# A change to a kernel

A Trainium2 kernel in raw Bass. Each change is traced through the code before it is run; then its result is given, and at the end why.

## The inputs

From the reference program:

~~~python
kernel_name = 'mk_dlrm_tower_d1_rec_r8_74e773'
~~~

The reference program's inputs, by name, type and shape:

~~~text
dense_ctx: float32 [2048, 16]
ids: int32 [2048, 32]
tbl_0: float32 [125000, 64]
tbl_1: float32 [1000, 64]
tbl_2: float32 [1250, 64]
tbl_3: float32 [1000, 64]
tbl_4: float32 [12500, 64]
tbl_5: float32 [12500, 64]
tbl_6: float32 [12500, 64]
tbl_7: float32 [125000, 64]
tbl_8: float32 [12500, 64]
tbl_9: float32 [12500, 64]
tbl_10: float32 [12500, 64]
tbl_11: float32 [1000, 64]
tbl_12: float32 [1250, 64]
tbl_13: float32 [1250, 64]
tbl_14: float32 [12500, 64]
tbl_15: float32 [1250, 64]
tbl_16: float32 [1250, 64]
tbl_17: float32 [1000, 64]
tbl_18: float32 [1250, 64]
tbl_19: float32 [1000, 64]
tbl_20: float32 [1250, 64]
tbl_21: float32 [1000, 64]
tbl_22: float32 [1000, 64]
tbl_23: float32 [12500, 64]
tbl_24: float32 [1000, 64]
tbl_25: float32 [12500, 64]
tbl_26: float32 [1250, 64]
tbl_27: float32 [1000, 64]
tbl_28: float32 [1000, 64]
tbl_29: float32 [1250, 64]
tbl_30: float32 [1250, 64]
tbl_31: float32 [1000, 64]
W_top1: float32 [512, 512]
b_top1: float32 [512]
W_top2: float32 [512, 256]
b_top2: float32 [256]
W_top3: float32 [256, 1]
L0_rec_kernel: float32 [64, 496, 64]
~~~

## The kernel

This version passes the check below.

~~~python
from contextlib import ExitStack
import numpy as np
import concourse.bass as bass
from concourse import mybir
BATCH = 2048
FIELDS = 32
EMBED = 64
DENSE = 16
HID1 = 512
HID2 = 256
P = 128
PARTS = [512, 768, 768]
WIDE = max(PARTS)
BANK = 512
SLOT = 2 * BANK
STEPS = FIELDS - 1
PAIRS = FIELDS // 2
STAGES = 5
PAIR_SLOTS = PAIRS + 2
FEEDS = 3
AHEAD = 1
PRODUCT_COLS = 8 * WIDE
PREP_AHEAD = 4
MLP_FROM, MLP_PER_STEP, TURN_AT, SPLIT_AT = 2, 2, 1, 4
GROUP = 4
K_COLS = FIELDS * EMBED
PREP = 1024
F32 = mybir.dt.float32
F32R = mybir.dt.float32r
I32 = mybir.dt.int32
ALU = mybir.AluOpType
ACTF = mybir.ActivationFunctionType
PART_AT = [sum(PARTS[:n]) for n in range(len(PARTS))]
CHUNKS = [-(-w // BANK) for w in PARTS]
CHUNK = [w // c for w, c in zip(PARTS, CHUNKS)]
BLOCKS = [w // P for w in PARTS]
PER_BANK = [BANK // w for w in CHUNK]
BUNDLE = [2 * b // c for b, c in zip(PER_BANK, CHUNKS)]
RING = [PRODUCT_COLS // w // GROUP * GROUP for w in PARTS]
assert sum(PARTS) == BATCH and max(CHUNKS) <= 2
def tiles_of(j):
    return (j + 1) // 2
def tiles_until(j):
    return sum(tiles_of(s) for s in range(1, j + 1))
TILES = tiles_until(STEPS)
SUM_ROWS = TILES * 2
KTILES = SUM_ROWS // P
KTILE = TILES // KTILES
GROUPS = TILES // GROUP
PREPS = TILES * P // (2 * PREP)
assert SUM_ROWS == HID1 and SUM_ROWS % P == 0
def tile_number(n, j, p):
    return n * TILES + tiles_until(j - 1) + p
def pair_number(n, p):
    return n * PAIRS + p
def sums_until(n, g, c):
    return GROUPS * sum(CHUNKS[:n]) + g * CHUNKS[n] + c + 1
def pair_index(i, j):
    return i * (FIELDS - 1) - i * (i - 1) // 2 + (j - i - 1)
def sum_row(t):
    return t // KTILE, 32 * (t % GROUP) + 2 * (t % KTILE // GROUP)
def rows_of_top1():
    rows, spare = np.zeros(SUM_ROWS, np.int64), []
    for j in range(1, FIELDS):
        for p in range(tiles_of(j)):
            q, at = sum_row(tile_number(0, j, p))
            for s in range(2):
                if 2 * p + s < j:
                    rows[P * q + at + s] = pair_index(2 * p + s, j)
                else:
                    rows[P * q + at + s] = FIELDS * (FIELDS - 1) // 2 + len(spare)
                    spare.append(P * q + at + s)
    assert len(spare) == DENSE
    return rows, spare
def k_at(j):
    return P * tiles_until(j - 1)
def k_cols(j):
    return P * tiles_of(j)
def bundles_of(n, j):
    bundles, p = [], 0
    while p < tiles_of(j):
        size = 1
        while (size < BUNDLE[n] and p + size < tiles_of(j)
               and (tiles_until(j - 1) + p + size) % RING[n]
               and pair_number(n, p + size) % PAIR_SLOTS):
            size += 1
        bundles.append((p, size))
        p += size
    return bundles
def make_plan():
    steps = [(n, j) for n in range(len(PARTS)) for j in range(1, FIELDS)]
    def pair_for(s):
        if s < len(steps):
            n, j = steps[s]
            if j == 1 or j % 2 == 0:
                return n, j // 2
    plan, preps = [], [("prep", m) for m in range(PREPS)]
    plan += preps[:2]
    preps = preps[2:]
    for s in range(AHEAD + 1):
        if pair_for(s):
            plan += [("turn", *pair_for(s)), ("split", *pair_for(s))]
        if s < AHEAD:
            plan.append(("feed", *steps[s]))
    plan += [("load", *steps[s]) for s in range(FEEDS - 1)]
    waiting = []
    for n in range(len(PARTS)):
        sums = [(g, c) for g in range(GROUPS) for c in range(CHUNKS[n])]
        def sum_next():
            g, c = sums.pop(0)
            plan.append(("sum", n, g, c))
            if (g + 1) * GROUP % KTILE == 0:
                q = (g + 1) * GROUP // KTILE - 1
                plan.append(("z", n, q, c))
                if c == CHUNKS[n] - 1:
                    plan.append(("dense", n, q))
        starts = []
        for j in range(1, FIELDS):
            s = n * STEPS + j - 1
            if s + FEEDS - 1 < len(steps):
                plan.append(("load", *steps[s + FEEDS - 1]))
            if s + AHEAD < len(steps):
                plan.append(("feed", *steps[s + AHEAD]))
            while preps and k_at(min(j + PREP_AHEAD + 1, FIELDS)) > preps[0][1] * 2 * PREP:
                plan.append(preps.pop(0))
            if j >= MLP_FROM:
                for _ in range(MLP_PER_STEP):
                    if waiting:
                        plan.append(waiting.pop(0))
            bundles = bundles_of(n, j)
            last = len(bundles) - 1
            turned = pair_for(s + AHEAD + 1)
            for k, (p, size) in enumerate(bundles):
                starts.append(tiles_until(j - 1) + p)
                plan.append(("tile", n, j, p, size))
                while sums and len(starts) >= 4 and GROUP * (sums[0][0] + 1) <= starts[-2 - 2 * sums[0][1]]:
                    sum_next()
                if turned and k == min(TURN_AT, last):
                    plan.append(("turn", *turned))
                if turned and k == min(SPLIT_AT, last):
                    plan.append(("split", *turned))
        while sums:
            sum_next()
        for c in range(CHUNKS[n]):
            waiting += [("mlp", n, c, 1, m) for m in range(HID1 // P)]
            waiting += [("mlp", n, c, 2, m) for m in range(HID2 // P)]
            waiting += [("mlp", n, c, 3, 0)]
    return plan + waiting
PLAN = make_plan()
UNITS = [x[1:] for x in PLAN if x[0] == "mlp"]
SLOTTED = [x for x in PLAN if x[0] in ("tile", "mlp")]
SLOT_OF = {x: k for k, x in enumerate(SLOTTED)}
KEPT = [x[1:] for x in PLAN if x[0] == "z"]
def sum_bank(n, q, c):
    return c if CHUNKS[n] == 2 else q % 2
def tower_kernel(nc, dense_t, ids, tables, k_rec, w1, b1, w2, b2, w3, out):
    spare_in = [[(d, row) for d, row in enumerate(rows_of_top1()[1]) if row // P == q] for q in range(KTILES)]
    ctx = ExitStack()
    with ctx:
        def sb(name, shape, dt=F32):
            return ctx.enter_context(nc.sbuf_tensor(name, shape, dt))
        def sem(name):
            return ctx.enter_context(nc.semaphore(name))
        k_store = nc.dram_tensor("k_store", [P, TILES * P], F32, kind="Internal").ap()
        pair_emb = sb("pair_emb", [P, PAIR_SLOTS, WIDE])
        pair_hi = sb("pair_hi", [P, 2, WIDE], F32R)
        pair_lo = sb("pair_lo", [P, 2, WIDE], F32R)
        emb_hi = sb("emb_hi", [P, FEEDS, WIDE], F32R)
        emb_lo = sb("emb_lo", [P, FEEDS, WIDE], F32R)
        k_split = sb("k_split", [P, FEEDS, K_COLS], F32R)
        product = sb("product", [P, PRODUCT_COLS])
        stage = sb("stage", [P, STAGES, max(BLOCKS), 2, EMBED])
        zt = sb("zt", [P, KTILES, WIDE])
        h1 = sb("h1", [P, HID1 // P, max(CHUNK)])
        h2 = sb("h2", [P, HID2 // P, max(CHUNK)])
        w1_sb = sb("w1_sb", [P, KTILES, HID1])
        w2_sb = sb("w2_sb", [P, HID1 // P, HID2])
        w3_sb = sb("w3_sb", [P, HID2 // P])
        b1_sb = sb("b1_sb", [P, HID1 // P])
        b2_sb = sb("b2_sb", [P, HID2 // P])
        ids_sb = sb("ids_sb", [P, BATCH // P, FIELDS], I32)
        ident = sb("ident", [P, P])
        ones_sel = sb("ones_sel", [P, 62])
        y_sb = sb("y_sb", [1, BATCH])
        free = WIDE - PARTS[0]
        prep_slots = -(-PREP // free)
        prep_cols = PREP // prep_slots
        assert 4 * prep_slots <= PAIRS and prep_cols * prep_slots == PREP and 2 * PREP <= HID1 // P * max(CHUNK)
        def prep_raw(m):
            at = m % 2 * PREP
            return h1[:, :, :].rearrange("p m n -> p (m n)")[:, at:at + PREP].rearrange("p (x n) -> p x n", n=prep_cols)
        def prep_part(part, m):
            at = (2 * part + m % 2) * prep_slots
            return pair_emb[:, at:at + prep_slots, PARTS[0]:PARTS[0] + prep_cols]
        products_ps = ctx.enter_context(nc.psum_tensor("products_ps", [P, 2 * SLOT], F32))
        turned_ps = ctx.enter_context(nc.psum_tensor("turned_ps", [P, 2 * BANK], F32))
        sums_ps = ctx.enter_context(nc.psum_tensor("sums_ps", [P, 2, BANK], F32))
        def slot_ps(x):
            k, n = SLOT_OF[x] % 2, x[1]
            pitch = CHUNK[n] if PER_BANK[n] > 1 else BANK
            return products_ps[:, k * SLOT:(k + 1) * SLOT].rearrange("p (x n) -> p x n", n=pitch)[:, :, 0:CHUNK[n]]
        def turned_at(r):
            w = PARTS[r // PAIRS]
            at = BANK * (r % 2) if w <= BANK else 0
            return turned_ps[:, at:at + w]
        ids_in = sem("ids_in")
        weights_in = sem("weights_in")
        consts = sem("consts")
        ident_cleared = sem("ident_cleared")
        sel_cleared = sem("sel_cleared")
        gathered = [sem(f"gathered{s}") for s in range(STAGES)]
        pair_turned = sem("pair_turned")
        pair_ready = sem("pair_ready")
        hi_ready = sem("hi_ready")
        lo_ready = sem("lo_ready")
        emb_fed = [sem(f"emb_fed{s}") for s in range(FEEDS)]
        k_raw_in = [sem(f"k_raw_in{s}") for s in range(2)]
        k_hi_ready = sem("k_hi_ready")
        k_lo_ready = sem("k_lo_ready")
        k_stored = [sem(f"k_stored{s}") for s in range(2)]
        k_loaded = [sem(f"k_loaded{s}") for s in range(FEEDS)]
        tile_made = sem("tile_made")
        multiplied = sem("multiplied")
        summed = sem("summed")
        z_copied = sem("z_copied")
        dense_placed = [sem(f"dense_placed{q}") for q in range(KTILES)]
        unit_made = sem("unit_made")
        unit_kept = sem("unit_kept")
        y_out = sem("y_out")
        def gathers_until(n, p):
            r = pair_number(n, p)
            return sum(2 * BLOCKS[x // PAIRS] for x in range(r % STAGES, r + 1, STAGES))
        def step_number(n, j):
            return n * STEPS + j - 1
        def tiles_before_step(s):
            n, j = s // STEPS, s % STEPS + 1
            return n * TILES + tiles_until(j)
        def wait_pair_fed(engine, r):
            n, p = r // PAIRS, r % PAIRS
            for j in (2 * p, 2 * p + 1):
                if j >= 1:
                    s = step_number(n, j)
                    engine.wait_ge(emb_fed[s % FEEDS], 16 * 4 * (s // FEEDS + 1))
        def wait_stored(engine, m):
            for k in (m - 1, m):
                if k >= 0:
                    engine.wait_ge(k_stored[k % 2], 16 * 4 * (k // 2 + 1))
        block = ctx.enter_context(nc.Block())
        @block.sync
        def _(sp):
            def load_k_raw(m):
                if m >= 2:
                    sp.wait_ge(k_lo_ready, m - 1)
                sp.dma_start(prep_raw(m), k_rec[m].rearrange("p (x n) -> p x n", n=prep_cols)).then_inc(k_raw_in[m % 2], 16)
            sp.dma_start(ids_sb[:, :, :], ids).then_inc(ids_in, 16)
            load_k_raw(0)
            load_k_raw(1)
            sp.dma_start(w1_sb[:, :, :], w1.rearrange("(q p) n -> p q n", p=P)).then_inc(weights_in, 16)
            sp.dma_start(w2_sb[:, :, :], w2.rearrange("(q p) n -> p q n", p=P)).then_inc(weights_in, 16)
            with nc.allow_non_contiguous_dma(reason="a few hundred values"):
                sp.dma_start(w3_sb[:, :], w3.rearrange("(q p) o -> p (q o)", p=P)).then_inc(weights_in, 16)
                sp.dma_start(b1_sb[:, :], b1.rearrange("(q p) -> p q", p=P)).then_inc(weights_in, 16)
                sp.dma_start(b2_sb[:, :], b2.rearrange("(q p) -> p q", p=P)).then_inc(weights_in, 16)
            for what, *x in PLAN:
                if what == "load":
                    n, j = x
                    s = step_number(n, j)
                    if s >= FEEDS:
                        sp.wait_ge(tile_made, tiles_before_step(s - FEEDS))
                    if n == 0:
                        wait_stored(sp, (k_at(j) + k_cols(j) - 1) // (2 * PREP))
                    sp.dma_start(k_split[:, s % FEEDS, 0:k_cols(j)].bitcast(F32),
                                 k_store[:, k_at(j):k_at(j) + k_cols(j)]).then_inc(k_loaded[s % FEEDS], 16)
                elif what == "feed":
                    n, j = x
                    s, w = step_number(n, j), PARTS[n]
                    if s >= FEEDS:
                        sp.wait_ge(tile_made, tiles_before_step(s - FEEDS))
                    r = pair_number(n, j // 2)
                    sp.wait_ge(lo_ready, r + 1)
                    own = slice(EMBED * (j % 2), EMBED * (j % 2) + EMBED)
                    for part, to in ((pair_hi, emb_hi), (pair_lo, emb_lo)):
                        for rows in range(2):
                            sp.dma_start(to[EMBED * rows:EMBED * (rows + 1), s % FEEDS, 0:w].bitcast(F32),
                                         part[own, r % 2, 0:w].bitcast(F32)).then_inc(emb_fed[s % FEEDS], 16)
                elif what == "prep":
                    m, = x
                    sp.wait_ge(k_lo_ready, m + 1)
                    for part in range(2):
                        for half in range(2):
                            cols = slice((2 * m + half) * PREP, (2 * m + half + 1) * PREP)
                            sp.dma_start(k_store[EMBED * part:EMBED * (part + 1), cols].rearrange("p (x n) -> p x n", n=prep_cols),
                                         prep_part(part, m)[EMBED * half:EMBED * (half + 1)]).then_inc(k_stored[m % 2], 16)
                    if m + 2 < PREPS:
                        load_k_raw(m + 2)
                elif what == "dense":
                    n, q = x
                    sp.wait_ge(z_copied, KEPT.index((n, q, CHUNKS[n] - 1)) + 1)
                    for d, row in spare_in[q]:
                        sp.dma_start(zt[row % P:row % P + 1, row // P, 0:PARTS[n]],
                                     dense_t[d:d + 1, PART_AT[n]:PART_AT[n] + PARTS[n]]).then_inc(dense_placed[q], 16)
            sp.wait_ge(unit_kept, len(UNITS))
            sp.dma_start(out, y_sb[:, :]).then_inc(y_out, 16)
            sp.wait_ge(y_out, 16)
        @block.gpsimd
        def _(pool):
            nc.gpsimd.memset(ident[:, :], 0.0).then_inc(ident_cleared, 1)
            pool.wait_ge(ident_cleared, 1)
            nc.gpsimd.affine_select(out=ident[:, :], in_=ident[:, :], compare_op=ALU.not_equal, fill=1.0,
                                    base=0, pattern=[[-1, P]], channel_multiplier=1).then_inc(consts, 1)
            pool.wait_ge(ids_in, 16)
            for n in range(len(PARTS)):
                for p in range(PAIRS):
                    r = pair_number(n, p)
                    if r >= STAGES:
                        pool.wait_ge(pair_turned, r - STAGES + 1)
                    for f in range(2):
                        for t in range(BLOCKS[n]):
                            nc.gpsimd.indirect_dma_start(
                                stage[:, r % STAGES, t, f, :], None, tables[2 * p + f],
                                bass.IndirectOffsetOnAxis(
                                    ap=ids_sb[:, PART_AT[n] // P + t, 2 * p + f:2 * p + f + 1], axis=0),
                            ).then_inc(gathered[r % STAGES], 16)
        @block.scalar
        def _(act):
            for what, *x in PLAN:
                if what == "prep":
                    m, = x
                    act.wait_ge(k_raw_in[m % 2], 16 * (m // 2 + 1))
                    if m >= 2:
                        act.wait_ge(k_stored[m % 2], 16 * 4 * (m // 2))
                    nc.scalar.activation(prep_part(0, m).bitcast(F32R), prep_raw(m), ACTF.Copy).then_inc(k_hi_ready, 1)
                elif what == "turn":
                    n, p = x
                    r, w = pair_number(n, p), PARTS[n]
                    act.wait_ge(pair_turned, r + 1)
                    if n == 1:
                        wait_stored(act, PREPS - 1)
                    if r >= PAIR_SLOTS:
                        before = r - PAIR_SLOTS
                        act.wait_ge(multiplied, tile_number(before // PAIRS, STEPS, before % PAIRS) + 1)
                    nc.scalar.activation(pair_emb[:, r % PAIR_SLOTS, 0:w], turned_at(r), ACTF.Copy).then_inc(pair_ready, 1)
                    if r >= 2:
                        wait_pair_fed(act, r - 2)
                    nc.scalar.activation(pair_hi[:, r % 2, 0:w], turned_at(r), ACTF.Copy).then_inc(hi_ready, 1)
                elif what == "z":
                    n, q, c = x
                    act.wait_ge(summed, sums_until(n, GROUPS // KTILES * (q + 1) - 1, c))
                    if n >= 1 and q == 0:
                        act.wait_ge(unit_made, UNITS.index((n - 1, CHUNKS[n - 1] - 1, 1, HID1 // P - 1)) + 1)
                    w = CHUNK[n]
                    nc.scalar.activation(zt[:, q, c * w:(c + 1) * w], sums_ps[:, sum_bank(n, q, c), 0:w], ACTF.Copy).then_inc(z_copied, 1)
                elif what == "mlp":
                    n, c, layer, m = x
                    act.wait_ge(unit_made, UNITS.index((n, c, layer, m)) + 1)
                    if n == 0 and c == 0 and layer == 1 and m == 0:
                        act.wait_ge(weights_in, 16 * 5)
                    ps, w = slot_ps((what, *x))[:, 0, :], CHUNK[n]
                    if layer == 1:
                        nc.scalar.activation(h1[:, m, 0:w], ps, ACTF.Relu, bias=b1_sb[:, m:m + 1]).then_inc(unit_kept, 1)
                    elif layer == 2:
                        nc.scalar.activation(h2[:, m, 0:w], ps, ACTF.Relu, bias=b2_sb[:, m:m + 1]).then_inc(unit_kept, 1)
                    else:
                        at = PART_AT[n] + c * w
                        nc.scalar.activation(y_sb[:, at:at + w], ps[0:1, :], ACTF.Copy).then_inc(unit_kept, 1)
        @block.vector
        def _(dve):
            nc.vector.memset(ones_sel[:, :], 0.0).then_inc(sel_cleared, 1)
            dve.wait_ge(sel_cleared, 1)
            nc.vector.memset(ones_sel[0:EMBED, 30:31], 1.0).then_inc(consts, 1)
            nc.vector.memset(ones_sel[EMBED:P, 31:32], 1.0).then_inc(consts, 1)
            for what, *x in PLAN:
                if what == "prep":
                    m, = x
                    dve.wait_ge(k_hi_ready, m + 1)
                    nc.vector.tensor_tensor(prep_part(1, m).bitcast(F32R), prep_raw(m), prep_part(0, m),
                                            ALU.subtract).then_inc(k_lo_ready, 1)
                elif what == "split":
                    n, p = x
                    r, w = pair_number(n, p), PARTS[n]
                    dve.wait_ge(hi_ready, r + 1)
                    nc.vector.tensor_tensor(pair_lo[:, r % 2, 0:w], turned_at(r), pair_hi[:, r % 2, 0:w].bitcast(F32),
                                            ALU.subtract).then_inc(lo_ready, 1)
                elif what == "tile":
                    n, j, p, size = x
                    t, w = tiles_until(j - 1) + p, PARTS[n]
                    if p == 0:
                        dve.wait_ge(pair_ready, pair_number(n, tiles_of(j) - 1) + 1)
                    dve.wait_ge(tile_made, n * TILES + t + size)
                    if t + size > RING[n]:
                        dve.wait_ge(summed, sums_until(n, (t + size - 1 - RING[n]) // GROUP, CHUNKS[n] - 1))
                    elif n >= 1:
                        dve.wait_ge(summed, sums_until(n - 1, GROUPS - 1, CHUNKS[n - 1] - 1))
                    at = pair_number(n, p) % PAIR_SLOTS
                    if CHUNKS[n] == 1:
                        pairs = pair_emb[:, at:at + size, 0:w]
                    else:
                        pairs = pair_emb[:, at, 0:w].rearrange("p (x n) -> p x n", n=CHUNK[n])
                    kept = product[:, t % RING[n] * w:(t % RING[n] + size) * w].rearrange("p (x n) -> p x n", n=CHUNK[n])
                    nc.vector.tensor_tensor(kept, slot_ps((what, *x))[:, 0:size * CHUNKS[n], :], pairs,
                                            ALU.mult).then_inc(multiplied, size)
        @block.tensor
        def _(pe):
            pe.wait_ge(consts, 3)
            def claim_slot(x):
                k = SLOT_OF[x]
                if k >= 2:
                    before = SLOTTED[k - 2]
                    if before[0] == "tile":
                        _, n, j, p, size = before
                        pe.wait_ge(multiplied, tile_number(n, j, p) + size)
                    else:
                        pe.wait_ge(unit_kept, UNITS.index(before[1:]) + 1)
            for what, *x in PLAN:
                if what == "turn":
                    n, p = x
                    r = pair_number(n, p)
                    pe.wait_ge(gathered[r % STAGES], 16 * gathers_until(n, p))
                    out = r if max(PARTS[n], PARTS[(r - 1) // PAIRS]) > BANK else r - 1
                    if out >= 1:
                        pe.wait_ge(lo_ready, out)
                    for t in range(BLOCKS[n]):
                        rows = stage[:, r % STAGES, t, :, :].rearrange("p f e -> p (f e)")
                        last = nc.tensor.transpose(turned_at(r)[:, t * P:(t + 1) * P], rows, ident[:, :])
                    last.then_inc(pair_turned, 1)
                elif what == "tile":
                    n, j, p, size = x
                    s, w = step_number(n, j), CHUNK[n]
                    if p == 0:
                        pe.wait_ge(emb_fed[s % FEEDS], 16 * 4 * (s // FEEDS + 1))
                        pe.wait_ge(k_loaded[s % FEEDS], 16 * (s // FEEDS + 1))
                    claim_slot((what, *x))
                    ps = slot_ps((what, *x))
                    for k in range(size):
                        weights = k_split[:, s % FEEDS, (p + k) * P:(p + k + 1) * P]
                        for c in range(CHUNKS[n]):
                            cols = slice(c * w, (c + 1) * w)
                            to = ps[:, k * CHUNKS[n] + c, :]
                            nc.tensor.matmul(to, weights, emb_lo[:, s % FEEDS, cols], start=True, stop=False)
                            last = nc.tensor.matmul(to, weights, emb_hi[:, s % FEEDS, cols], start=False, stop=True)
                    last.then_inc(tile_made, size)
                elif what == "sum":
                    n, g, c = x
                    pe.wait_ge(multiplied, n * TILES + GROUP * (g + 1))
                    q, row = sum_row(GROUP * g)
                    bank, w = sum_bank(n, q, c), CHUNK[n]
                    if row == 0:
                        before = [k for k, y in enumerate(KEPT[:KEPT.index((n, q, c))]) if sum_bank(*y) == bank]
                        if before:
                            pe.wait_ge(z_copied, before[-1] + 1)
                    for k in range(GROUP):
                        at = (GROUP * g + k) % RING[n] * PARTS[n] + c * w
                        last = nc.tensor.matmul(sums_ps[32 * k:32 * k + 32, bank, 0:w], ones_sel[:, 30 - row:62 - row],
                                                product[:, at:at + w], start=(row == 0), stop=(row == 30))
                    last.then_inc(summed, 1)
                elif what == "mlp":
                    n, c, layer, m = x
                    u = UNITS.index((n, c, layer, m))
                    if layer == 1 and m == 0:
                        pe.wait_ge(weights_in, 16 * 5)
                    elif m == 0:
                        pe.wait_ge(unit_kept, u)
                    claim_slot((what, *x))
                    ps, w = slot_ps((what, *x))[:, 0, :], CHUNK[n]
                    cols = slice(m * P, (m + 1) * P)
                    if layer == 1:
                        terms = [(w1_sb[:, q, cols], zt[:, q, c * w:(c + 1) * w]) for q in range(KTILES)]
                    elif layer == 2:
                        terms = [(w2_sb[:, q, cols], h1[:, q, 0:w]) for q in range(HID1 // P)]
                    else:
                        terms = [(w3_sb[:, q:q + 1], h2[:, q, 0:w]) for q in range(HID2 // P)]
                    to = ps[0:1, :] if layer == 3 else ps
                    for k, (weights, moving) in enumerate(terms):
                        if layer == 1 and m == 0:
                            pe.wait_ge(z_copied, KEPT.index((n, k, c)) + 1)
                            pe.wait_ge(dense_placed[k], 16 * len(spare_in[k]) * (n + 1))
                        last = nc.tensor.matmul(to, weights, moving, start=(k == 0), stop=(k == len(terms) - 1))
                    last.then_inc(unit_made, 1)
def kernel(**inputs):
    import concourse.bacc as bacc
    from concourse.bass_utils import run_bass_kernel_spmd
    rows, _ = rows_of_top1()
    k = np.asarray(inputs["L0_rec_kernel"])
    k_rec = np.zeros((EMBED, SUM_ROWS, EMBED), k.dtype)
    for j in range(1, FIELDS):
        at = k_at(j) // EMBED
        k_rec[:, at:at + j] = k[:, [pair_index(i, j) for i in range(j)]]
    k_rec = k_rec.reshape(EMBED, PREPS, 2, PREP).transpose(1, 2, 0, 3).reshape(PREPS, P, PREP)
    laid_out = {
        "dense_t": np.ascontiguousarray(np.asarray(inputs["dense_ctx"]).T),
        "ids": np.ascontiguousarray(np.asarray(inputs["ids"]).reshape(BATCH // P, P, FIELDS).transpose(1, 0, 2)),
        "k_rec": k_rec,
        "w1": np.ascontiguousarray(np.asarray(inputs["W_top1"])[rows]),
        "b1": inputs["b_top1"], "w2": inputs["W_top2"], "b2": inputs["b_top2"], "w3": inputs["W_top3"],
        **{f"tbl_{f}": inputs[f"tbl_{f}"] for f in range(FIELDS)},
    }
    nc = bacc.Bacc("TRN2", target_bir_lowering=False, num_devices=1)
    arrays, aps = {}, {}
    for name, a in laid_out.items():
        a = np.ascontiguousarray(a)
        arrays[f"in_{name}"] = a
        aps[name] = nc.dram_tensor(f"in_{name}", a.shape, mybir.dt.from_np(a.dtype), kind="ExternalInput").ap()
    out = nc.dram_tensor("out_y", [BATCH, 1], F32, kind="ExternalOutput").ap()
    tower_kernel(nc, aps["dense_t"], aps["ids"], [aps[f"tbl_{f}"] for f in range(FIELDS)], aps["k_rec"],
                 aps["w1"], aps["b1"], aps["w2"], aps["b2"], aps["w3"], out.rearrange("b o -> o b"))
    return run_bass_kernel_spmd(nc, [arrays], core_ids=[0]).results[0]["out_y"]
~~~

## The check

Each version is built for the chip and then run in the instruction-level simulator with its race detector on. The run must end, and the outputs must be finite and agree with the reference within bounds. A version can fail by a data race, a semaphore race, a deadlock, NaN or inf, wrong values, a read of memory that it has not written, or a refusal by the build. The simulator fills memory that was never written with NaN and refuses most reads of bytes that still belong to an earlier tile.

## Change 1, to the kernel above

~~~diff
--- before.py
+++ after.py
@@ -13,6 +13,7 @@
 WIDE = max(PARTS)
 BANK = 512
 SLOT = 2 * BANK
+SLOTS = 3
 STEPS = FIELDS - 1
 PAIRS = FIELDS // 2
 STAGES = 5
@@ -21,7 +22,7 @@
 AHEAD = 1
 PRODUCT_COLS = 8 * WIDE
 PREP_AHEAD = 4
-MLP_FROM, MLP_PER_STEP, TURN_AT, SPLIT_AT = 2, 2, 1, 4
+MLP_FROM, MLP_PER_STEP, TURN_AT, SPLIT_AT = 2, 2, 1, 3
 GROUP = 4
 K_COLS = FIELDS * EMBED
 PREP = 1024
@@ -148,7 +149,7 @@
     return plan + waiting
 PLAN = make_plan()
 UNITS = [x[1:] for x in PLAN if x[0] == "mlp"]
-SLOTTED = [x for x in PLAN if x[0] in ("tile", "mlp")]
+SLOTTED = [x for x in PLAN if x[0] in ("tile", "turn", "mlp")]
 SLOT_OF = {x: k for k, x in enumerate(SLOTTED)}
 KEPT = [x[1:] for x in PLAN if x[0] == "z"]
 def sum_bank(n, q, c):
@@ -192,17 +193,15 @@
         def prep_part(part, m):
             at = (2 * part + m % 2) * prep_slots
             return pair_emb[:, at:at + prep_slots, PARTS[0]:PARTS[0] + prep_cols]
-        products_ps = ctx.enter_context(nc.psum_tensor("products_ps", [P, 2 * SLOT], F32))
-        turned_ps = ctx.enter_context(nc.psum_tensor("turned_ps", [P, 2 * BANK], F32))
+        products_ps = ctx.enter_context(nc.psum_tensor("products_ps", [P, SLOTS * SLOT], F32))
         sums_ps = ctx.enter_context(nc.psum_tensor("sums_ps", [P, 2, BANK], F32))
         def slot_ps(x):
-            k, n = SLOT_OF[x] % 2, x[1]
+            k, n = SLOT_OF[x] % SLOTS, x[1]
             pitch = CHUNK[n] if PER_BANK[n] > 1 else BANK
             return products_ps[:, k * SLOT:(k + 1) * SLOT].rearrange("p (x n) -> p x n", n=pitch)[:, :, 0:CHUNK[n]]
-        def turned_at(r):
-            w = PARTS[r // PAIRS]
-            at = BANK * (r % 2) if w <= BANK else 0
-            return turned_ps[:, at:at + w]
+        def turned_at(n, p):
+            at = SLOT_OF["turn", n, p] % SLOTS * SLOT
+            return products_ps[:, at:at + PARTS[n]]
         ids_in = sem("ids_in")
         weights_in = sem("weights_in")
         consts = sem("consts")
@@ -334,15 +333,15 @@
                     n, p = x
                     r, w = pair_number(n, p), PARTS[n]
                     act.wait_ge(pair_turned, r + 1)
+                    if r >= 2:
+                        wait_pair_fed(act, r - 2)
+                    nc.scalar.activation(pair_hi[:, r % 2, 0:w], turned_at(n, p), ACTF.Copy).then_inc(hi_ready, 1)
                     if n == 1:
                         wait_stored(act, PREPS - 1)
                     if r >= PAIR_SLOTS:
                         before = r - PAIR_SLOTS
                         act.wait_ge(multiplied, tile_number(before // PAIRS, STEPS, before % PAIRS) + 1)
-                    nc.scalar.activation(pair_emb[:, r % PAIR_SLOTS, 0:w], turned_at(r), ACTF.Copy).then_inc(pair_ready, 1)
-                    if r >= 2:
-                        wait_pair_fed(act, r - 2)
-                    nc.scalar.activation(pair_hi[:, r % 2, 0:w], turned_at(r), ACTF.Copy).then_inc(hi_ready, 1)
+                    nc.scalar.activation(pair_emb[:, r % PAIR_SLOTS, 0:w], turned_at(n, p), ACTF.Copy).then_inc(pair_ready, 1)
                 elif what == "z":
                     n, q, c = x
                     act.wait_ge(summed, sums_until(n, GROUPS // KTILES * (q + 1) - 1, c))
@@ -379,7 +378,7 @@
                     n, p = x
                     r, w = pair_number(n, p), PARTS[n]
                     dve.wait_ge(hi_ready, r + 1)
-                    nc.vector.tensor_tensor(pair_lo[:, r % 2, 0:w], turned_at(r), pair_hi[:, r % 2, 0:w].bitcast(F32),
+                    nc.vector.tensor_tensor(pair_lo[:, r % 2, 0:w], turned_at(n, p), pair_hi[:, r % 2, 0:w].bitcast(F32),
                                             ALU.subtract).then_inc(lo_ready, 1)
                 elif what == "tile":
                     n, j, p, size = x
@@ -404,11 +403,14 @@
             pe.wait_ge(consts, 3)
             def claim_slot(x):
                 k = SLOT_OF[x]
-                if k >= 2:
-                    before = SLOTTED[k - 2]
+                if k >= SLOTS:
+                    before = SLOTTED[k - SLOTS]
                     if before[0] == "tile":
                         _, n, j, p, size = before
                         pe.wait_ge(multiplied, tile_number(n, j, p) + size)
+                    elif before[0] == "turn":
+                        pe.wait_ge(lo_ready, pair_number(*before[1:]) + 1)
+                        pe.wait_ge(pair_ready, pair_number(*before[1:]) + 1)
                     else:
                         pe.wait_ge(unit_kept, UNITS.index(before[1:]) + 1)
             for what, *x in PLAN:
@@ -416,12 +418,10 @@
                     n, p = x
                     r = pair_number(n, p)
                     pe.wait_ge(gathered[r % STAGES], 16 * gathers_until(n, p))
-                    out = r if max(PARTS[n], PARTS[(r - 1) // PAIRS]) > BANK else r - 1
-                    if out >= 1:
-                        pe.wait_ge(lo_ready, out)
+                    claim_slot((what, *x))
                     for t in range(BLOCKS[n]):
                         rows = stage[:, r % STAGES, t, :, :].rearrange("p f e -> p (f e)")
-                        last = nc.tensor.transpose(turned_at(r)[:, t * P:(t + 1) * P], rows, ident[:, :])
+                        last = nc.tensor.transpose(turned_at(n, p)[:, t * P:(t + 1) * P], rows, ident[:, :])
                     last.then_inc(pair_turned, 1)
                 elif what == "tile":
                     n, j, p, size = x
~~~

### Trace

1. The hunks in order.
- `SLOTS = 3` is a new constant. `SPLIT_AT` goes from 4 to 3, which moves the ("split", n, p) entries of PLAN.
- `SLOTTED` now also holds the "turn" entries, so `SLOT_OF` is renumbered.
- `turned_ps` is dropped and `products_ps` grows to 3 slots of 2 banks. `slot_ps` uses `% SLOTS`, and `turned_at(n, p)` returns the head of a slot.
- In the scalar "turn", the `pair_hi` copy now precedes the `pair_emb` copy.
- The vector "split" reads `turned_at(n, p)`.
- `claim_slot` looks back 3 entries and gains a "turn" branch on `lo_ready` and `pair_ready`.
- The tensor "turn" loses its `lo_ready` wait and calls `claim_slot`.

2. PSUM space. `products_ps` is 3 * 1024 fp32 = 12 KiB per partition, or 6 banks. `sums_ps` is 2 * 512 fp32, or 2 banks. The total is 8 banks of 2 KiB, which is exactly 16 KiB = 16384 bytes. Before, it was 4 + 2 + 2 = 8 as well, so it fits.

3. Shapes. `turned_at` starts at 0, 1024 or 2048 and is 512 or 768 wide. The transposes write 128-column blocks. With 768 columns, block 3 covers columns 384 to 511 and block 4 starts at 512, so no block crosses a bank. `slot_ps` has pitch 512 for every part (512 // 512 = 1 and 512 // 384 = 1), which gives two bank-sized entries per slot. The operands are legal: TensorE writes fp32 to PSUM, and ScalarE and VectorE read it, one PSUM tensor input in the subtract.

4. Keys. `SLOT_OF["turn", n, p]` matches the PLAN tuple ("turn", n, p), and `claim_slot((what, *x))` builds the same tuple. `before[1:]` of a turn is (n, p), so `pair_number(*before[1:])` is right. `slot_ps` is called only for tile and mlp, where `x[1]` is n.

5. Can a claim wait on a split that the plan places later? In one step the order is tile 0, tile 1, turn, tile 2, tile 3, split, tile 4. If the turn has slot index K, tiles 2 and 3 have K+1 and K+2, and tile 4 has K+3. Tile 4 on TensorE waits for that turn's `lo_ready`, and VectorE performs the split before it multiplies tile 4. With `SPLIT_AT` at 4, the split would have come after tile 4 on VectorE while tile 4 needed it; the value 3 avoids that. With a short step, last = 0 gives tile 0, turn, split; last = 2 gives tile 0, tile 1, turn, tile 2, split. The first turn and split entries are turn, split, turn, split. The mlp entries stand ahead of a step's tiles, so none falls between a turn and its split. This closes.

6. Does the scalar queue introduce a cycle? `pair_hi` waits for the feeds of pair r-2. For turn (n, p) in step 2p-2, those are steps 2p-4 and 2p-3, whose feed entries are earlier. At a part boundary, turn (n, 1) sits in step 31 of part n-1 and needs steps 30 and 31, both already fed in plan order. `pair_emb` waits for `multiplied` of pair r-18: for r = 18 that is step 31 of part 0, while the turn sits in step 2 of part 1. For r = 34 it is pair 16, step 31 of part 1, while the turn sits in step 2 of part 2. `wait_stored` for n == 1 refers to preps placed in part 0. All waits point to earlier plan entries, so there is no cycle.

7. Slot reuse. A tile's slot is freed by `multiplied`, an mlp's by `unit_kept`, and a turn's by both `lo_ready` (VectorE's read) and `pair_ready` (ScalarE's second read). `hi_ready` is covered because VectorE waits for it before the split. TensorE therefore never writes a slot with a reader still in it. Matmul groups restart with `start=True`, so a transpose that used the bank earlier leaves no partial sum behind.

8. SBUF hazards after the swap. `pair_lo` at r % 2 is rewritten after `hi_ready` r+1, which follows ScalarE's wait on the feeds of r-2. `pair_emb` keeps its `wait_stored` and `multiplied` waits directly in front of its write. Tiles wait for `pair_ready` before reading it. No SBUF hazard is left.

9. The swapped scalar copies and PSUM. Formerly ScalarE read `turned_at` for `pair_emb`, then for `pair_hi`, and only the second incremented `hi_ready`; VectorE's split then began after both scalar reads. Now `pair_hi` comes first and increments `hi_ready`. VectorE passes `dve.wait_ge(hi_ready, r + 1)` and reads `turned_at(n, p)`, while ScalarE goes straight on to its second read of `turned_at(n, p)` for `pair_emb`. What orders those two reads?

10. For r = 0: `SLOT_OF["turn", 0, 0]` = 0, so both reads take columns 0 to 511 of bank 0, all 128 partitions. ScalarE meets no further wait, since n == 0 and r < 18. VectorE waits only for `hi_ready` >= 1. The split does not wait for `pair_ready`, and the copy does not wait for `lo_ready`. Each reads 512 elements, hundreds of nanoseconds, so they overlap. For r = 16 both read 768 columns across two banks, and the only extra scalar wait is on stores that should be long finished.

11. Is an overlap of two reads harmless? As data it is: neither writes those bytes. But the Trainium skill's PSUM page says that two engines on one bank and quadrant at once raise a collision, ScalarE read against VectorE read included, that readers then mostly get wrong data, and that hardware does not arbitrate. The old order kept every bank to one engine at a time; this order does not. The later `claim_slot` waits protect only against TensorE's next write, so they do not close it.

12. Remaining places: `sums_ps` is untouched. `lo_ready`, `pair_ready` and `hi_ready` each keep one incrementing engine, and the waits are monotone, so there is no semaphore race. The values would be those of the reference if reads were harmless.

13. Weighing. Space, deadlock, slot reuse and SBUF order close. The one fault is the unordered pair of ScalarE and VectorE reads of one PSUM bank, met at the first turn and repeated for each pair. The forecast is a PSUM bank conflict. The remaining doubt is whether the simulator's detector counts two reads; if it does not, nothing else found stands against a pass.

Verdict before the run: it fails with a data race (chance of passing: 36 in 100).

### Result

The version failed with a data race.

~~~text
PsumBankConflict: PSUM bank conflict (core 0): DVE READ(products_ps) and the earlier Activation READ(products_ps) both use PSUM bank 0, partitions 0-31, and nothing orders them: the earlier instruction is Activation instruction #4 and engine DVE is only synchronized with Activation instructions through #3.
Prior Instruction I-2619 : ACT Activation out=[dt.float32@pair_emb_set:[[13824, 128], [1, 512]]] in=[dt.float32@products_ps_set:[[3072, 128], [1, 512]], 0, 1, 0] func=ActivationFunctionType.Copy  update:S[pair_ready]++1
Current Instruction I-3080 : DVE TensorTensor wait:S[hi_ready]>=1 out=[dt.float32r@pair_lo_set:[[1536, 128], [1, 512]]] in=[dt.float32@products_ps_set:[[3072, 128], [1, 512]], dt.float32@pair_hi_set:[[1536, 128], [1, 512]]] op=AluOpType.subtract  update:S[lo_ready]++1
~~~

## Trying a fix

Steps 9 to 11 found this fault. Activation instruction #4 is the `pair_emb` copy of turn (0, 0), which updates `pair_ready`; the DVE subtract waits only for `hi_ready` >= 1, which covers Activation through #3. Both read bank 0, columns 0 to 511. The copy must wait for the split's `lo_ready`.

~~~diff
--- before.py
+++ after.py
@@ -342,4 +342,5 @@
                         before = r - PAIR_SLOTS
                         act.wait_ge(multiplied, tile_number(before // PAIRS, STEPS, before % PAIRS) + 1)
+                    act.wait_ge(lo_ready, r + 1)
                     nc.scalar.activation(pair_emb[:, r % PAIR_SLOTS, 0:w], turned_at(n, p), ACTF.Copy).then_inc(pair_ready, 1)
                 elif what == "z":
~~~

Each turned slot is now read in the order `pair_hi`, split, `pair_emb`, with `hi_ready` and `lo_ready` between engines, so the first change's order survives. The new risk is a cycle: ScalarE stands still until the split. Only tiles 2 and 3 fall between a turn and its split; they claim older slots and need no `pair_ready`. A z copy there is first needed four tiles later. A hidden second fault remains the main doubt. Chance of passing: 87 in 100.

The patched version passed the check.

The run bears out the cause: one wait per turn sufficed in the simulator (no chip run). The patch cures the fault, giving up the overlap of the `pair_emb` copy with the split. "must wait" is too strong: a split waiting for `pair_ready` also orders the reads. "Only tiles 2 and 3 fall between a turn and its split" is false: sum, z and dense entries can too. "A z copy there is first needed four tiles later" holds only for TensorE's next sum in that bank: the dense entry right behind such a z copy waits for it on the sync queue.

## Why change 1 failed

The rule that decides the case is in the Trainium skill's PSUM page: two engines may not use one bank and quadrant unordered, reads included. Before the change, the last scalar read carried `hi_ready`, so the split began after both. That page measured ScalarE-read with VectorE-read raising an error on trn2 and mostly returning wrong data, so a chip is exposed too when the reads overlap (this kernel: not run).

The trace in hindsight. The forecast was right. Step 9 decided it, by asking what orders the second scalar read against the split, and step 10 named the pair and bank. Step 10's stores that "should be long finished" is a guess about timing, but nothing rests on it. The result settles step 13's open doubt: the detector does count two reads. The clean findings of steps 5 to 8 on deadlock and reuse were not reached by the failing run; the patched version, which adds one wait, passed with the same slots and claims.

To carry over. When an engine's accesses to one PSUM bank are reordered, check which of them carries the semaphore that releases another engine to the same bank and quadrant; an access left behind that increment, with no other wait to order it, conflicts even when both engines only read.
